# A change to a kernel

A Trainium2 kernel in raw Bass. Each change is traced through the code before it is run; then its result is given, and at the end why.

## The inputs

From the reference program:

~~~python
kernel_name = 'mk_sandwich_d1_jaxref_r8_3c449b'
_drawn_inputs = setup_inputs
def setup_inputs(seed: int=0):
    np.random.seed(seed)
    _w = jnp.asarray
    def _L0_attn_setup():
        import jax, jax.numpy as jnp
        import numpy as np
        DIM = 128
        N_HEADS = 16
        N_KV = 4
        HEAD_DIM = DIM // N_HEADS
        GROUP = N_HEADS // N_KV
        KV_DIM = N_KV * HEAD_DIM
        B, S = (2, 256)
        key = jax.random.key(seed)
        ks = jax.random.split(key, 5)
        scale = 1.0 / np.sqrt(DIM)
        return {'x': jax.random.normal(ks[0], (B, S, DIM), dtype=jnp.float32), 'W_qkv': jax.random.normal(ks[1], (DIM, DIM + 2 * KV_DIM), dtype=jnp.float32) * scale, 'b_qkv': jnp.zeros((DIM + 2 * KV_DIM,), dtype=jnp.float32), 'W_out': jax.random.normal(ks[2], (DIM, DIM), dtype=jnp.float32) * scale, 'b_out': jnp.zeros((DIM,), dtype=jnp.float32)}
    _L0_attn_in = _L0_attn_setup()
    def _L0_ffn_setup():
        import jax, jax.numpy as jnp
        import numpy as np
        THRESH_FACTOR = 0.7
        def ternary_quantize(w):
            delta = THRESH_FACTOR * jnp.mean(jnp.abs(w))
            return jnp.where(w > delta, 1.0, jnp.where(w < -delta, -1.0, 0.0)).astype(w.dtype)
        key = jax.random.key(seed)
        k1, k2, k3 = jax.random.split(key, 3)
        B, S, D_IN, D_OUT = (8, 512, 128, 128)
        inp = {'input': jax.random.normal(k1, (B, S, D_IN), dtype=jnp.float32), 'weight': jax.random.normal(k2, (D_OUT, D_IN), dtype=jnp.float32) * (1.0 / np.sqrt(D_IN)), 'alpha': jnp.ones((1,), dtype=jnp.float32), 'bias': jax.random.normal(k3, (D_OUT,), dtype=jnp.float32) * (1.0 / np.sqrt(D_IN))}
        return inp
    _L0_ffn_in = _L0_ffn_setup()
    _d = {'L0_attn_x': _L0_attn_in['x'], 'L0_attn_W_qkv': _L0_attn_in['W_qkv'], 'L0_attn_b_qkv': _L0_attn_in['b_qkv'], 'L0_attn_W_out': _L0_attn_in['W_out'], 'L0_attn_b_out': _L0_attn_in['b_out'], 'L0_ffn_weight': _L0_ffn_in['weight'], 'L0_ffn_alpha': _L0_ffn_in['alpha'], 'L0_ffn_bias': _L0_ffn_in['bias']}
    _x0 = _d['L0_attn_x']
    _d['L0_attn_x'] = jax.random.normal(jax.random.fold_in(jax.random.key(seed), 1), (32, 256, 128), dtype=_x0.dtype)
    del _x0
    return _d
def setup_inputs(seed=0):
    import zlib
    import numpy as np
    out = dict(_drawn_inputs(seed))
    spreads = {'L0_attn_b_qkv': (0.0, 0.1), 'L0_attn_b_out': (0.0, 0.1)}
    factors = {'L0_ffn_bias': 8.0}
    for name, (base, spread) in spreads.items():
        noise = np.random.default_rng([zlib.crc32(name.encode()), seed]).standard_normal(out[name].shape)
        drawn = base * np.exp(spread * noise) if base else spread * noise
        out[name] = jnp.asarray(drawn.astype(out[name].dtype))
    for name, factor in factors.items():
        out[name] = (out[name] * factor).astype(out[name].dtype)
    return out
~~~

## The kernel

This version passes the check below. Parts that the changes do not touch are left out, as marked.

~~~python
from contextlib import ExitStack
import concourse.bass as bass
from concourse import mybir
F32 = mybir.dt.float32
BF16 = mybir.dt.bfloat16
ALU = mybir.AluOpType
ACT = mybir.ActivationFunctionType
AX_X = mybir.AxisListType.X
B, S, D = 32, 256, 128
NH, NKV, HD = 16, 4, 8
G = NH // NKV
NLO = 2
BL = 64
NB = S // BL
TT = S // 128
# ... lines 16 to 29 stand in the diff
    def on(self, lag):
        return 0 <= self.t0 - lag < B
    def b(self, lag):
        return self.t0 - lag
    def n(self, lag, per, more=0):
        v = per * (self.t0 - lag) + more
        return v if self.it is None else self.it * (RING * per) + v
    def group(self, first):
        v = (self.t0 - first) // GRP
        return v if self.it is None else self.it + v
def run_steps(eng, step):
    for t in range(FIRST):
        step(Step(t))
    with eng.Fori(0, LOOPS) as it:
        for j in range(RING):
# ... lines 45 to 54 stand in the diff
        def psum(name, shape):
            return ctx.enter_context(nc.psum_tensor(name, shape, F32))
        def sem(name):
            return ctx.enter_context(nc.semaphore(name))
        wq_sb = sb("wq_sb", [D, 128], F32)
        wk_sb = sb("wk_sb", [D, 128], F32)
        wv_sb = sb("wv_sb", [D, 32], F32)
# ... lines 62 to 79 stand in the diff
        wneg = sb("wneg", [D, D], F32)
        wsum = sb("wsum", [D, 1], F32)
        delta = sb("delta", [D, 2], F32)
        weff = sb("weff", [D, D], F32)
        X = sb("X", [128, B * TT, D], F32)
        xn1 = sb("xn1", [128, TT, D], F32)
        xn1T = sb("xn1T", [128, S], F32)
        QK = sb("QK", [128, 2, S], F32)
# ... lines 88 to 104 stand in the diff
        A2 = sb("A2", [128, TT, D], F32)
        xn3 = sb("xn3", [128, TT, D], F32)
        xn3T = sb("xn3T", [128, S], F32)
        F1 = sb("F1", [128, TT, D], F32)
        F2 = sb("F2", [128, TT, D], F32)
        stats = [sb(f"stats{i}", [128, TT, 6], F32) for i in range(4)]
        mv = [sb(f"mv{i}", [128, TT, 2], F32) for i in range(4)]
        vareps = [sb(f"vareps{i}", [128, TT], F32) for i in range(4)]
        mhalf = sb("mhalf", [128, TT], F32)
        rstd = [sb(f"rstd{i}", [128, TT], F32) for i in range(4)]
        ps_st = [psum(f"ps_st{i}", [128, 2, 512]) for i in range(2)]
        ps_mx = [psum(f"ps_mx{i}", [128, 512]) for i in range(2)]
        ps_y = psum("ps_y", [128, NLO, S])
        ps_w = psum("ps_w", [128, 512])
        s_const = sem("s_const")
        s_passed = sem("s_passed")
        s_x = sem("s_x")
# ... lines 122 to 127 stand in the diff
        s_ln = [sem(f"s_ln{i}") for i in range(4)]
        s_rstd = [sem(f"s_rstd{i}") for i in range(4)]
        s_xn1 = sem("s_xn1")
        s_xt_ps = sem("s_xt_ps")
        s_xt = sem("s_xt")
# ... lines 133 to 139 stand in the diff
        s_p2 = sem("s_p2")
        s_p3 = sem("s_p3")
        s_kp = sem("s_kp")
        s_stack = [sem(f"s_stack{i}") for i in range(2)]
        s_mx_ps = sem("s_mx_ps")
        s_mx = sem("s_mx")
        s_mp = sem("s_mp")
        s_mt_ps = sem("s_mt_ps")
        s_mt = sem("s_mt")
        s_mrow = sem("s_mrow")
        s_st_ps = sem("s_st_ps")
        s_exp = sem("s_exp")
        s_pv = sem("s_pv")
# ... lines 153 to 158 stand in the diff
        s_a1 = sem("s_a1")
        s_a2 = sem("s_a2")
        s_x1 = sem("s_x1")
        s_xn3 = sem("s_xn3")
        s_x3_ps = sem("s_x3_ps")
        s_x3 = sem("s_x3")
        s_ff_ps = sem("s_ff_ps")
# ... lines 166 to 179 stand in the diff
            for back in range(1, (FFN + 1) * len(ORDER)):
                ago, k = -((at - back) // len(ORDER)), (at - back) % len(ORDER)
                lag, freed = WORK[ORDER[k]]
                if 0 <= s.t0 - ago - lag < B:
                    per = 2 if freed is s_qk else 1
                    return freed, s.n(lag, per, per * (1 - ago))
            return None, 0
        def settle(eng):
            eng.sem_inc(s_passed, 1)
        block = ctx.enter_context(nc.Block())
        @block.sync
        def _(sp):
            xv = x.rearrange("(n b) (j p) d -> n p (b j) d", b=GRP, p=128)
            ov = out.rearrange("(n b) (j p) d -> n p (b j) d", b=GRP, p=128)
            def rows(g):
                return X[:, bass.ds(g * (GRP * TT), GRP * TT), :]
            def load(g):
                sp.dma_start(rows(g), xv[bass.ds(g, 1)].rearrange("n p r d -> (n p) r d")).then_inc(s_x, 16)
# ... lines 198 to 224 stand in the diff
                    if b >= RING:
                        sp.wait_ge(s_st_ps, s.n(PROJ, CHUNKS, CHUNKS * (1 - RING)))
                    sp.dma_start(q[MAXROW:MAXROW + 2, :, :], zrow[:, :]).then_inc(s_stack[i], 16)
                    sp.wait_ge(s_p1, s.n(PROJ, 1, 1))
                    for c in (0, 1, 2):
                        sp.dma_start(q[8 * c:8 * c + 8, :, :], part1[i][:, 0, :]).then_inc(s_stack[i], 16)
                    sp.wait_ge(s_p2, s.n(PROJ, 1, 1))
                    for c in (3, 4):
# ... lines 233 to 243 stand in the diff
                    sp.dma_start(ov[bass.ds(g, 1)].rearrange("n p r d -> (n p) r d"), rows(g)).then_inc(s_store, 16)
            run_steps(sp, step)
# ... lines 246 to 256 stand in the diff
                gp.wait_ge(s_ln[k], s.n(lag, 3, 3))
                if s.b(lag) >= 1:
                    gp.wait_ge((s_xn1, s_a2, s_xn3, s_f2)[k], s.n(lag, 1))
# ... lines 260 to 281 stand in the diff
                                     ALU.subtract).then_inc(s_p3, 1)
                inverse(s, OUT, 1)
                if s.on(OUT):
                    xs = X[:, bass.ds(s.n(OUT, TT), TT), :]
                    gp.wait_ge(s_a2, s.n(OUT, 1, 1))
                    settle(gp)
# ... lines 288 to 293 stand in the diff
                    settle(gp)
                    gp.tensor_tensor(xs, xs, F2[:], ALU.add).then_inc(s_fin, 1)
            run_steps(gp, step)
        @block.scalar
        def _(act):
            def exp(s, n):
                if not s.on(ATT):
                    return
                banks = ST_CHUNKS[n][2]
                act.wait_ge(s_st_ps, s.n(ATT, CHUNKS, n + 1))
                if s.b(ATT) * CHUNKS + n >= 2:
                    act.wait_ge(s_pv, s.n(ATT, CHUNKS, n - 1))
                nc.scalar.activation(PT[n % 2][:, 0:512 * banks],
                                     ps_st[n % 2][:, 0:banks, :].rearrange("p a c -> p (a c)"),
                                     ACT.Exp, scale=SCALE).then_inc(s_exp, 1)
            def step(s):
# ... lines 310 to 328 stand in the diff
                        act.wait_ge(s_ff_ps, s.n(FFN, 1))
                    nc.scalar.copy(xn3T[:], ps_w[:, 0:S]).then_inc(s_x3, 1)
                exp(s, 1)
                if s.on(PROJ):
                    act.wait_ge(s_qk_ps, s.n(PROJ, 1, 1))
                    if s.b(PROJ) >= 1:
                        act.wait_ge(s_r1, s.n(PROJ, 1))
                    nc.scalar.activation(QK[:, 0, :], ps_w[:, 0:S], ACT.Identity, bias=bq_sb[:, 0:1]).then_inc(s_qk, 1)
                    nc.scalar.activation(QK[:, 1, :], ps_w[:, S:2 * S], ACT.Identity,
                                         bias=bk_sb[:, 0:1]).then_inc(s_qk, 1)
                for n in range(2, CHUNKS):
                    exp(s, n)
            act.wait_ge(s_const, CONST)
            run_steps(act, step)
        @block.vector
# ... lines 344 to 382 stand in the diff
            dve.wait_ge(s_wchain, 4)
            nc.vector.tensor_scalar(delta[:, 1:2], delta[:, 0:1], -1.0, None, ALU.mult).then_inc(s_wchain, 1)
            dve.wait_ge(s_wchain, 5)
            nc.vector.tensor_scalar(wabs[:], wf_sb[:], delta[:, 0:1], None, ALU.is_gt).then_inc(s_wchain, 1)
            nc.vector.tensor_scalar(wneg[:], wf_sb[:], delta[:, 1:2], None, ALU.is_lt).then_inc(s_wchain, 1)
            dve.wait_ge(s_wchain, 7)
# ... lines 389 to 394 stand in the diff
                last.then_inc(s_ln[k], 1)
                dve.wait_ge(s_ln[k], s.n(lag, 3, 1))
                if s.b(lag) >= 1:
                    dve.wait_ge((s_xn1, s_a2, s_xn3, s_f2)[k], s.n(lag, 1))
                settle(dve)
                for j in range(TT):
                    last = nc.vector.bn_aggr(mv[k][:, j, :], stats[k][:, j, :])
                last.then_inc(s_ln[k], 1)
                dve.wait_ge(s_ln[k], s.n(lag, 3, 2))
                nc.vector.tensor_scalar(vareps[k][:], mv[k][:, :, 1], EPS, None, ALU.add).then_inc(s_ln[k], 1)
            def norm(s, lag, k, src, dst, done):
                dve.wait_ge(s_rstd[k], s.n(lag, 1, 1))
                for j in range(TT):
                    last = nc.vector.tensor_scalar(dst[:, j, :], src(j), mv[k][:, j, 0:1], rstd[k][:, j:j + 1],
                                                   ALU.subtract, ALU.mult)
                last.then_inc(done, 1)
            def x_tile(s, lag):
                return lambda j: X[:, bass.ds(s.n(lag, TT, j), 1), :].rearrange("p a d -> p (a d)")
# ... lines 413 to 429 stand in the diff
                if s.on(TURN):
# ... lines 431 to 437 stand in the diff
                if s.on(PROJ):
                    if s.t0 % GRP == 0:
                        dve.wait_ge(s_x, (s.group(0) + 1) * 16)
                    spread(s, PROJ, 0, x_tile(s, PROJ))
                maxima(s, 0)
                if s.on(PROJ):
# ... lines 444 to 454 stand in the diff
                        b2 = s.b(PROJ) // 2
                        dve.wait_ge(s_stack[i], b2 * STACK if s.it is None else s.it * (2 * STACK) + b2 * STACK)
                    nc.vector.tensor_copy(part1[i][:], QK[:]).then_inc(s_p1, 1)
                maxima(s, 3)
# ... lines 459 to 472 stand in the diff
                maxima(s, 5)
                maxima(s, 6)
                if s.on(OUT):
                    dve.wait_ge(s_op_ps, s.n(OUT, 1, 1))
                    if s.b(OUT) >= 1:
                        dve.wait_ge(s_a2, s.n(OUT, 1))
                    nc.vector.tensor_tensor(A1[:], ps_w[:, 0:S].rearrange("p (j d) -> p j d", j=TT), bo_sb[:],
                                            ALU.add).then_inc(s_a1, 1)
                    dve.wait_ge(s_a1, s.n(OUT, 1, 1))
                    spread(s, OUT, 1, lambda j: A1[:, j, :])
                maxima(s, 7)
                if s.on(OUT):
                    if s.b(OUT) >= 1:
                        dve.wait_ge(s_x1, s.n(OUT, 1))
                    norm(s, OUT, 1, lambda j: A1[:, j, :], A2, s_a2)
                if s.on(PROJ):
# ... lines 489 to 497 stand in the diff
                    dve.wait_ge(s_x1, s.n(OUT, 1, 1))
                    spread(s, OUT, 2, x_tile(s, OUT))
                if s.on(FFN):
                    dve.wait_ge(s_ff_ps, s.n(FFN, 1, 1))
                    if s.b(FFN) >= 1:
                        dve.wait_ge(s_f2, s.n(FFN, 1))
                    nc.vector.tensor_tensor(F1[:], ps_w[:, 0:S].rearrange("p (j d) -> p j d", j=TT), bf_sb[:],
                                            ALU.add).then_inc(s_f1, 1)
                    dve.wait_ge(s_f1, s.n(FFN, 1, 1))
                    spread(s, FFN, 3, lambda j: F1[:, j, :])
# ... lines 508 to 512 left out
                if s.on(FFN):
                    if s.b(FFN) >= 1:
                        dve.wait_ge(s_fin, s.n(FFN, 1))
                    norm(s, FFN, 3, lambda j: F1[:, j, :], F2, s_f2)
            run_steps(dve, step)
# ... lines 518 to 527 stand in the diff
                    pe.wait_ge(sm, v)
            def st(s, n):
# ... lines 530 to 611 stand in the diff
                pv(s, 0)
                if s.on(PROJ):
                    pe.wait_ge(s_xn1, s.n(PROJ, 1, 1))
                    take(s, "x1")
                    for j in range(TT):
                        last = pe.transpose(ps_w[:, 128 * j:128 * j + 128], xn1[:, j, :], id_sb[:])
                    last.then_inc(s_xt_ps, 1)
                mx(s, 2)
                if s.on(FFN):
                    pe.wait_ge(s_xn3, s.n(FFN, 1, 1))
                    take(s, "x3")
                    for j in range(TT):
                        last = pe.transpose(ps_w[:, 128 * j:128 * j + 128], xn3[:, j, :], id_sb[:])
                    last.then_inc(s_x3_ps, 1)
                st(s, 2)
                pv(s, 1)
                if s.on(PROJ):
                    pe.wait_ge(s_xt, s.n(PROJ, 1, 1))
                    take(s, "qk")
                    pe.matmul(ps_w[:, 0:S], wq_sb[:], xn1T[:], start=True, stop=True)
                    pe.matmul(ps_w[:, S:2 * S], wk_sb[:], xn1T[:], start=True, stop=True).then_inc(s_qk_ps, 1)
                mx(s, 3)
                mx(s, 4)
                st(s, 3)
                pv(s, 2)
                if s.on(PROJ):
                    take(s, "v")
# ... lines 639 to 645 stand in the diff
                mx(s, 6)
                st(s, 4)
                pv(s, 3)
                if s.on(OUT):
                    pe.wait_ge(s_yn, s.n(OUT, 1, 1))
                    take(s, "op")
                    for j in range(TT):
                        for lo in range(NLO):
                            last = pe.matmul(ps_w[:, D * j:D * j + D], yn[:, lo, 128 * j:128 * j + 128],
                                             wo_sb[:, lo, :], start=(lo == 0), stop=(lo == NLO - 1))
                    last.then_inc(s_op_ps, 1)
# ... lines 657 to 659 left out
                if s.on(FFN):
                    pe.wait_ge(s_x3, s.n(FFN, 1, 1))
                    take(s, "ff")
                    for j in range(TT):
                        last = pe.matmul(ps_w[:, D * j:D * j + D], xn3T[:, 128 * j:128 * j + 128], weff[:],
                                         start=True, stop=True)
                    last.then_inc(s_ff_ps, 1)
# ... lines 667 to 670 left out
def kernel(**inputs):
    import numpy as np
    import concourse.bacc as bacc
    from concourse.bass_utils import run_bass_kernel_spmd
    f = np.float32
    w_qkv = np.ascontiguousarray(inputs["L0_attn_W_qkv"])
    b_qkv = np.ascontiguousarray(inputs["L0_attn_b_qkv"])
    wq = w_qkv[:, :128].reshape(D, NH, HD).transpose(0, 2, 1).reshape(D, 128)
    bq = b_qkv[:128].reshape(NH, HD).T.reshape(128, 1)
# ... lines 680 to 713 stand in the diff
    got = run_bass_kernel_spmd(nc, [arrays], core_ids=[0])
    return got.results[0]["out"]
~~~

## The check

Each version is built for the chip and then run in the instruction-level simulator with its race detector on. The run must end, and the outputs must be finite and agree with the reference within bounds. A version can fail by a data race, a semaphore race, a deadlock, NaN or inf, wrong values, a read of memory that it has not written, or a refusal by the build. The simulator fills memory that was never written with NaN and refuses most reads of bytes that still belong to an earlier tile. The race detector takes semaphore waits and drains, with what follows from them, as order. Queue order serves between TensorE's matmuls and transposes, except in the row-tile case below; on another engine it does not order a compute instruction's write after an earlier compute instruction's read, whatever the distance. It also counts as data races, when nothing orders them, two engines on one PSUM bank and 32-partition quadrant, reads included; two matmuls from different row tiles of one tiling mode into one bank and quadrant; and two Pool instructions in which different Q7 cores both read or both write the same 16 partitions, the cores being counted from each operand's start partition. A wait on an engine's compute instruction covers its earlier compute instructions. Most reads of SBUF or PSUM bytes last written under another tensor's name are refused, padding included.

## Change 1, to the kernel above

~~~diff
--- before.py
+++ after.py
@@ -16,14 +16,15 @@
 EPS = 1e-5
 SCALE = HD ** -0.5
 BIG = 1.0e30
+SLOT = G * BL
 MAXROW = 6 * HD
 RING = 4
 GRP = 4
 CHUNKS = 6
 BANKS = 10
-PROJ, MAX, TURN, ATT, OUT, FFN = range(6)
+PROJ, MAX, TURN, ATT, DIV, OUT, FFN = range(7)
 STEPS = B + FFN
-FIRST, LOOPS = 6, 6
+FIRST, LOOPS = 7, 6
 class Step:
     def __init__(self, t0, it=None):
         self.t0, self.it = t0, it
@@ -45,10 +46,14 @@
             step(Step(FIRST + j, it))
     for t in range(FIRST + RING * LOOPS, STEPS):
         step(Step(t))
-ST_CHUNKS = [(lo, blocks, banks) for lo in range(NLO) for blocks, banks in (((0,), 2), ((1, 3), 2), ((2,), 1))]
-MX_BANKS = [(lo, g, n, blocks) for lo in range(NLO)
-            for g, n, blocks in ((0, 2, (3,)), (2, 2, (3,)), (0, 2, (2, 0)), (2, 2, (2, 0)), (0, 4, (1,)))]
-def build(nc, x, wq, wk, wv, wo, bq, bk, bv, bo, wf, alpha, bf, ident, qmask, kmask, vmask, densel, out):
+ST_CHUNKS = [(lo, mats, banks) for lo in range(NLO) for mats, banks in (
+    ([(0, True, 0, 1, 0), (0, False, 1, 1, 1), (0, False, 2, 2, 2)], 2),
+    ([(3, True, 3, 1, 0), (1, True, 1, 1, 1), (1, False, 2, 2, 2)], 2),
+    ([(2, True, 2, 1, 0), (2, False, 3, 1, 1)], 1))]
+PV_CHUNKS = [[(0, 0)], [(3, 0), (1, 1)], [(2, 0)]] * NLO
+MX_BANKS = [bank for kv in range(0, NKV, 2) for bank in (
+    [(kv, 3)], [(kv + 1, 3)], [(kv, 2), (kv, 0)], [(kv + 1, 2), (kv + 1, 0)], [(kv, 1), (kv + 1, 1)])]
+def build(nc, x, wq, wk, wv, wo, bq, bk, bo, wf, alpha, bf, ident, qfix, kfix, vmask, bvw, out):
     with ExitStack() as ctx:
         def sb(name, shape, dt):
             return ctx.enter_context(nc.sbuf_tensor(name, shape, dt))
@@ -62,18 +67,18 @@
         wo_sb = sb("wo_sb", [128, NLO, D], F32)
         bq_sb = sb("bq_sb", [128, 1], F32)
         bk_sb = sb("bk_sb", [128, 1], F32)
-        bv_sb = sb("bv_sb", [128, NB * NLO, 16], F32)
-        vbias = sb("vbias", [128, NB * NLO, 16], F32)
+        bv_sb = sb("bv_sb", [128, NLO, 128], F32)
         bo_sb = sb("bo_sb", [128, TT, D], F32)
         wf_sb = sb("wf_sb", [D, D], F32)
         al_sb = sb("al_sb", [128, 1], F32)
         bf_sb = sb("bf_sb", [128, TT, D], F32)
         id_sb = sb("id_sb", [128, 128], F32)
         idb = sb("idb", [128, 128], BF16)
-        qm_sb = sb("qm_sb", [128, BL], F32)
-        km_sb = sb("km_sb", [128, 2, BL], F32)
-        vm_sb = sb("vm_sb", [128, NLO * NB, 16], F32)
-        ds_sb = sb("ds_sb", [128, 2], F32)
+        qf_sb = sb("qf_sb", [128, S], F32)
+        kf_sb = sb("kf_sb", [128, 2, S], F32)
+        qfb = sb("qfb", [128, S], BF16)
+        kfb = sb("kfb", [128, 2 * S], BF16)
+        vm_sb = sb("vm_sb", [128, 2 * NLO * NB, HD], F32)
         ones = sb("ones", [128, 128], F32)
         zrow = sb("zrow", [2, NH * S], BF16)
         wabs = sb("wabs", [D, D], F32)
@@ -88,17 +93,19 @@
         part1 = [sb(f"part1_{i}", [128, 2, S], BF16) for i in range(2)]
         part2 = [sb(f"part2_{i}", [128, 2, S], BF16) for i in range(2)]
         part3 = [sb(f"part3_{i}", [128, 2, S], BF16) for i in range(2)]
-        kparts = [sb(f"kparts_{i}", [96, 2, S], BF16) for i in range(2)]
+        kparts = [sb(f"kparts_{i}", [96, S], BF16) for i in range(2)]
         rest = sb("rest", [128, 2, S], F32)
         QS = [sb(f"QS{i}", [128, NH, S], BF16) for i in range(RING)]
         KS = [sb(f"KS{i}", [128, NKV, 2, S], BF16) for i in range(RING)]
-        VB = [sb(f"VB{i}", [128, NB * NLO, 32], F32) for i in range(RING)]
-        M = [sb(f"M{i}", [128, NLO, G, NB], F32) for i in range(2)]
-        Mp = sb("Mp", [128, 2, NLO * G * NB], BF16)
-        MpT = sb("MpT", [2 * NLO * G * NB, 128], BF16)
+        VB = [sb(f"VB{i}", [128, NB * NLO * 2, 2 * HD], F32) for i in range(RING)]
+        M = [sb(f"M{i}", [128, NKV, 2, NB], F32) for i in range(2)]
+        Mp = sb("Mp", [128, 2, NKV * 2 * NB], BF16)
+        MpT = sb("MpT", [4 * NKV, 2 * S], BF16)
         PT = [sb(f"PT{i}", [128, 1024], F32) for i in range(2)]
         Y = sb("Y", [128, NLO, S], F32)
-        den = sb("den", [128, NLO, S], F32)
+        den = sb("den", [128, NLO * S // 16], F32)
+        rec = sb("rec", [128, NLO * S // 16], F32)
+        rec_dram = nc.dram_tensor("rec_dram", [8, NLO * S], F32).ap()
         rden = sb("rden", [128, NLO, S], F32)
         yn = sb("yn", [128, NLO, S], F32)
         A1 = sb("A1", [128, TT, D], F32)
@@ -122,6 +129,9 @@
         s_store = sem("s_store")
         s_setup = sem("s_setup")
         s_setg = sem("s_setg")
+        s_fix = sem("s_fix")
+        s_fixed = sem("s_fixed")
+        s_bo = sem("s_bo")
         s_wps = sem("s_wps")
         s_wchain = sem("s_wchain")
         s_weff = sem("s_weff")
@@ -133,7 +143,6 @@
         s_qk_ps = sem("s_qk_ps")
         s_qk = sem("s_qk")
         s_v_ps = sem("s_v_ps")
-        s_v = sem("s_v")
         s_vb = sem("s_vb")
         s_p1 = sem("s_p1")
         s_r1 = sem("s_r1")
@@ -153,6 +162,7 @@
         s_y = sem("s_y")
         s_den = sem("s_den")
         s_rec = sem("s_rec")
+        s_recd = sem("s_recd")
         s_shift = sem("s_shift")
         s_yn = sem("s_yn")
         s_op_ps = sem("s_op_ps")
@@ -166,14 +176,14 @@
         s_f1 = sem("s_f1")
         s_f2 = sem("s_f2")
         s_fin = sem("s_fin")
-        consts = [(wq_sb, wq), (wk_sb, wk), (wv_sb, wv), (wo_sb, wo), (bq_sb, bq), (bk_sb, bk), (bv_sb, bv),
-                  (bo_sb, bo), (wf_sb, wf), (al_sb, alpha), (bf_sb, bf), (id_sb, ident), (km_sb, kmask),
-                  (vm_sb, vmask), (ds_sb, densel), (qm_sb, qmask)]
+        consts = [(wq_sb, wq), (wk_sb, wk), (wv_sb, wv), (wo_sb, wo), (bq_sb, bq), (bk_sb, bk), (bv_sb, bvw),
+                  (bo_sb, bo), (wf_sb, wf), (al_sb, alpha), (bf_sb, bf), (id_sb, ident), (kf_sb, kfix),
+                  (vm_sb, vmask), (qf_sb, qfix)]
         CONST = 16 * len(consts)
         STACK = 16 * 10
-        SETUP = 7
+        FIXED = 16 * 2 * RING
         WORK = {"turn": (TURN, s_mt), "x1": (PROJ, s_xt), "x3": (FFN, s_x3), "qk": (PROJ, s_qk),
-                "v": (PROJ, s_v), "op": (OUT, s_a1), "ff": (FFN, s_f1)}
+                "v": (PROJ, s_vb), "op": (OUT, s_a1), "ff": (FFN, s_f1)}
         ORDER = list(WORK)
         def last_work(s, user):
             at = ORDER.index(user)
@@ -198,27 +208,29 @@
             load(0)
             for dst, src in consts:
                 sp.dma_start(dst[:], src).then_inc(s_const, 16)
-            sp.wait_ge(s_setup, SETUP)
+            sp.wait_ge(s_fix, 2)
+            for i in range(RING):
+                sp.dma_start(QS[i][MAXROW:128], qfb[MAXROW:128, :].unsqueeze(1)
+                             .broadcast_to([128 - MAXROW, NH, S])).then_inc(s_fixed, 16)
+                sp.dma_start(KS[i][MAXROW:128].rearrange("r h v s -> r h (v s)"), kfb[MAXROW:128, :].unsqueeze(1)
+                             .broadcast_to([128 - MAXROW, NKV, 2 * S])).then_inc(s_fixed, 16)
             sp.wait_ge(s_setg, 1)
-            sp.wait_ge(s_const, CONST)
+            sp.wait_ge(s_fixed, FIXED)
             def step(s):
                 if s.on(TURN):
                     sp.wait_ge(s_mt, s.n(TURN, 1, 1))
-                    q = QS[s.b(TURN) % RING]
-                    for hi in range(2):
-                        sp.dma_start(q[MAXROW:MAXROW + 2, 8 * hi:8 * hi + 8, :],
-                                     MpT[:, 64 * hi:64 * hi + 64]).then_inc(s_mrow, 16)
+                    sp.dma_start(QS[s.b(TURN) % RING][MAXROW:MAXROW + 2, :, :], MpT[:]).then_inc(s_mrow, 16)
                 if s.t0 % GRP == 3 and s.t0 < B - 1:
                     g = s.group(3 - GRP)
                     sp.wait_ge(s_x, g * 16)
                     settle(sp)
                     load(g)
-                if s.on(OUT):
-                    sp.wait_ge(s_rec, s.n(OUT, 1, 1))
-                    settle(sp)
-                    if s.b(OUT) >= 1:
-                        sp.wait_ge(s_yn, s.n(OUT, 1))
-                    sp.dma_start(rden[0:112], den[16:128]).then_inc(s_shift, 16)
+                if s.on(DIV):
+                    sp.wait_ge(s_y, s.n(DIV, 1, 1))
+                    if s.b(DIV) >= 1:
+                        settle(sp)
+                        sp.wait_ge(s_rec, s.n(DIV, 1))
+                    sp.dma_start(den[:], Y[HD:128:2 * HD].rearrange("r a s -> r (a s)")).then_inc(s_den, 16)
                 if s.on(PROJ):
                     b = s.b(PROJ)
                     q, k, i = QS[b % RING], KS[b % RING], b % 2
@@ -233,11 +245,22 @@
                         sp.dma_start(q[8 * c:8 * c + 8, :, :], part2[i][:, 0, :]).then_inc(s_stack[i], 16)
                     sp.wait_ge(s_p3, s.n(PROJ, 1, 1))
                     sp.dma_start(q[40:48, :, :], part3[i][:, 0, :]).then_inc(s_stack[i], 16)
+                if s.on(DIV):
+                    sp.wait_ge(s_rec, s.n(DIV, 1, 1))
+                    if s.b(DIV) >= 1:
+                        settle(sp)
+                        sp.wait_ge(s_yn, s.n(DIV, 1))
+                    sp.dma_start(rec_dram.rearrange("k (c n) -> (k c) n", c=16), rec[:]).then_inc(s_recd, 16)
+                    sp.wait_ge(s_recd, s.n(DIV, 16, 16))
+                    sp.dma_start(rden[:].rearrange("r a s -> r (a s)"),
+                                 rec_dram.unsqueeze(1).broadcast_to([8, 16, NLO * S])).then_inc(s_shift, 16)
+                if s.on(PROJ):
                     sp.wait_ge(s_kp, s.n(PROJ, 1, 1))
                     for r, n in ((0, 3), (24, 2), (40, 1)):
                         sp.dma_start(k[r:r + 8 * n].rearrange("r h v s -> r (h v s)"),
-                                     kparts[i][0:32 * n]).then_inc(s_stack[i], 16)
-                if s.on(FFN) and s.t0 % GRP == 0:
+                                     kparts[i][0:32 * n].unsqueeze(1).broadcast_to([32 * n, 2, S]))\
+                          .then_inc(s_stack[i], 16)
+                if s.on(FFN) and s.b(FFN) % GRP == GRP - 1:
                     g = s.group(FFN + GRP - 1)
                     sp.wait_ge(s_fin, s.n(FFN, 1, 1))
                     settle(sp)
@@ -246,11 +269,8 @@
             sp.wait_ge(s_store, 16 * (B // GRP))
         @block.gpsimd
         def _(gp):
-            gp.memset(zrow[:], 0.0)
             gp.memset(mhalf[:], -0.5)
-            for i in range(RING):
-                last = gp.memset(KS[i][0:64], 0.0)
-            gp.memset(rden[:], 1.0).then_inc(s_setg, 1)
+            gp.memset(zrow[:], 0.0).then_inc(s_setg, 1)
             def inverse(s, lag, k):
                 if not s.on(lag):
                     return
@@ -260,22 +280,11 @@
                 gp.tensor_tensor(rstd[k][:], vareps[k][:], mhalf[:], ALU.pow).then_inc(s_rstd[k], 1)
             def step(s):
                 inverse(s, PROJ, 0)
-                if s.on(OUT):
-                    gp.wait_ge(s_y, s.n(OUT, 1, 1))
-                    if s.b(OUT) >= 1:
-                        gp.wait_ge(s_shift, s.n(OUT, 16))
-                    settle(gp)
-                    gp.tensor_scalar(den[:], Y[:], ds_sb[:, 0:1], ds_sb[:, 1:2], ALU.mult, ALU.add).then_inc(s_den, 1)
                 if s.on(PROJ):
                     gp.wait_ge(s_p1, s.n(PROJ, 1, 1))
                     if s.b(PROJ) >= 1:
                         gp.wait_ge(s_p3, s.n(PROJ, 1))
                     gp.tensor_tensor(rest[:], QK[:], part1[s.b(PROJ) % 2][:], ALU.subtract).then_inc(s_r1, 1)
-                if s.on(OUT):
-                    gp.wait_ge(s_shift, s.n(OUT, 16, 16))
-                    if s.b(OUT) >= 1:
-                        gp.wait_ge(s_op_ps, s.n(OUT, 1))
-                    gp.tensor_tensor(yn[:], Y[:], rden[:], ALU.mult).then_inc(s_yn, 1)
                 if s.on(PROJ):
                     gp.wait_ge(s_p2, s.n(PROJ, 1, 1))
                     gp.tensor_tensor(part3[s.b(PROJ) % 2][:], rest[:], part2[s.b(PROJ) % 2][:],
@@ -288,6 +297,11 @@
                     gp.tensor_tensor(xs, xs, A2[:], ALU.add).then_inc(s_x1, 1)
                 inverse(s, OUT, 2)
                 inverse(s, FFN, 3)
+                if s.on(DIV):
+                    gp.wait_ge(s_shift, s.n(DIV, 16, 16))
+                    if s.b(DIV) >= 1:
+                        gp.wait_ge(s_op_ps, s.n(DIV, 1))
+                    gp.tensor_tensor(yn[:], Y[:], rden[:], ALU.mult).then_inc(s_yn, 1)
                 if s.on(FFN):
                     xs = X[:, bass.ds(s.n(FFN, TT), TT), :]
                     gp.wait_ge(s_f2, s.n(FFN, 1, 1))
@@ -310,19 +324,21 @@
                 if s.on(TURN):
                     act.wait_ge(s_mt_ps, s.n(TURN, 1, 1))
                     if s.b(TURN) >= 1:
-                        act.wait_ge(s_mrow, s.n(TURN, 32))
-                    nc.scalar.copy(MpT[:], ps_w[0:64, 0:128]).then_inc(s_mt, 1)
-                if s.on(OUT):
-                    act.wait_ge(s_pv, s.n(OUT, CHUNKS, CHUNKS))
-                    if s.b(OUT) >= 1:
-                        act.wait_ge(s_yn, s.n(OUT, 1))
+                        act.wait_ge(s_mrow, s.n(TURN, 16))
+                    nc.scalar.copy(MpT[:].rearrange("r (n i) -> r i n", i=NB),
+                                   ps_w[0:16, :].rearrange("r (i n) -> r i n", i=NB)).then_inc(s_mt, 1)
+                if s.on(DIV):
+                    act.wait_ge(s_pv, s.n(DIV, CHUNKS, CHUNKS))
+                    if s.b(DIV) >= 1:
+                        act.wait_ge(s_yn, s.n(DIV, 1))
                     nc.scalar.copy(Y[:], ps_y[:]).then_inc(s_y, 1)
                 exp(s, 0)
                 if s.on(PROJ):
                     act.wait_ge(s_xt_ps, s.n(PROJ, 1, 1))
                     if s.b(PROJ) >= 1:
                         act.wait_ge(s_v_ps, s.n(PROJ, 1))
-                    nc.scalar.copy(xn1T[:], ps_w[:, 0:S]).then_inc(s_xt, 1)
+                    nc.scalar.copy(xn1T[:].rearrange("p (n i) -> p i n", i=NB),
+                                   ps_w[:, 0:S].rearrange("p (i n) -> p i n", i=NB)).then_inc(s_xt, 1)
                 if s.on(FFN):
                     act.wait_ge(s_x3_ps, s.n(FFN, 1, 1))
                     if s.b(FFN) >= 1:
@@ -344,39 +360,21 @@
         def _(dve):
             dve.memset(ones[:], 1.0).then_inc(s_wchain, 1)
             dve.wait_ge(s_const, CONST)
+            nc.vector.tensor_copy(qfb[:], qf_sb[:]).then_inc(s_fix, 1)
+            nc.vector.tensor_copy(kfb[:], kf_sb[:].rearrange("p v s -> p (v s)")).then_inc(s_fix, 1)
             nc.vector.tensor_copy(idb[:], id_sb[:]).then_inc(s_setup, 1)
             for i in range(RING):
-                last = nc.vector.memset(QS[i][0:64], 0.0)
-            last.then_inc(s_setup, 1)
-            for i in range(RING):
-                for h in range(NH):
-                    last = nc.vector.tensor_copy(QS[i][64:128, h, :].rearrange("p (n c) -> p n c", n=NB),
-                                                 qm_sb[64:128, :].unsqueeze(1).broadcast_to([64, NB, BL]))
-            last.then_inc(s_setup, 1)
-            dve.wait_ge(s_setg, 1)
-            for i in range(RING):
-                for h in range(NKV):
-                    for v in range(2):
-                        last = nc.vector.tensor_copy(
-                            KS[i][32:128, h, v, :].rearrange("p (n c) -> p n c", n=NB)
-                            if False else KS[i][64:128, h, v, :].rearrange("p (n c) -> p n c", n=NB),
-                            km_sb[64:128, v, :].unsqueeze(1).broadcast_to([64, NB, BL]))
-            last.then_inc(s_setup, 1)
-            for i in range(RING):
-                for h in range(NKV):
-                    for v in range(2):
-                        last = nc.vector.tensor_copy(
-                            KS[i][32:64, h, v, :].rearrange("p (n c) -> p n c", n=NB),
-                            km_sb[32:64, v, :].unsqueeze(1).broadcast_to([32, NB, BL]))
-            last.then_inc(s_setup, 1)
-            for i in range(RING):
-                last = nc.vector.tensor_copy(VB[i][:, :, 16:32], vm_sb[:])
+                last = nc.vector.tensor_copy(VB[i][:, :, HD:2 * HD], vm_sb[:])
             last.then_inc(s_setup, 1)
             nc.vector.tensor_scalar(wneg[:], wf_sb[:], -1.0, None, ALU.mult).then_inc(s_wchain, 1)
             dve.wait_ge(s_wchain, 2)
             nc.vector.tensor_tensor(wabs[:], wf_sb[:], wneg[:], ALU.max).then_inc(s_wchain, 1)
             dve.wait_ge(s_wchain, 3)
             nc.vector.reduce_sum(wsum[:], wabs[:], AX_X).then_inc(s_setup, 1)
+            dve.wait_ge(s_wps, 1)
+            for j in range(TT):
+                last = nc.vector.tensor_tensor(bo_sb[:, j, :], ps_w[:, 128:256], bo_sb[:, j, :], ALU.add)
+            last.then_inc(s_bo, 1)
             dve.wait_ge(s_wps, 1)
             nc.vector.tensor_scalar(delta[:, 0:1], ps_w[:, 0:1], 1.0 / (D * D), 0.7, ALU.mult,
                                     ALU.mult).then_inc(s_wchain, 1)
@@ -389,6 +387,7 @@
             nc.vector.tensor_tensor(wneg[:], wabs[:], wneg[:], ALU.subtract).then_inc(s_wchain, 1)
             dve.wait_ge(s_wchain, 8)
             nc.vector.tensor_scalar(weff[:], wneg[:], al_sb[:, 0:1], None, ALU.mult).then_inc(s_weff, 1)
+            dve.wait_ge(s_bo, 1)
             def spread(s, lag, k, src):
                 for j in range(TT):
                     last = nc.vector.bn_stats(stats[k][:, j, :], src(j))
@@ -413,17 +412,21 @@
             def maxima(s, n):
                 if not s.on(MAX):
                     return
-                lo, g, heads, blocks = MX_BANKS[n]
                 if n == 0 and s.b(MAX) >= 2:
                     dve.wait_ge(s_mp, s.n(MAX, 2, -2))
                 dve.wait_ge(s_mx_ps, s.n(MAX, BANKS, n + 1))
+                m = M[s.b(MAX) % 2][:].rearrange("p k g i -> p (k g) i")
+                if MX_BANKS[n][0][1] == 1:
+                    parts = [(2 * MX_BANKS[n][0][0], 4, 1)]
+                else:
+                    parts = [(2 * kv, 2, i) for kv, i in MX_BANKS[n]]
                 at = 0
-                for i in blocks:
-                    w = BL * (i + 1)
+                for pair, pairs, i in parts:
+                    w = pairs * BL * (i + 1)
                     last = nc.vector.tensor_reduce(
-                        M[s.b(MAX) % 2][:, lo, g:g + heads, i],
-                        ps_mx[n % 2][:, at:at + heads * w].rearrange("p (h t) -> p h t", h=heads), AX_X, ALU.max)
-                    at += heads * w
+                        m[:, pair:pair + pairs, i],
+                        ps_mx[n % 2][:, at:at + w].rearrange("p (h t) -> p h t", h=pairs), AX_X, ALU.max)
+                    at += w
                 last.then_inc(s_mx, 1)
             def step(s):
                 i = s.b(PROJ) % 2
@@ -431,7 +434,7 @@
                     dve.wait_ge(s_mx, s.n(TURN, BANKS, BANKS))
                     if s.b(TURN) >= 1:
                         dve.wait_ge(s_mt_ps, s.n(TURN, 1))
-                    m = M[s.b(TURN) % 2][:].rearrange("p a g i -> p (a g i)")
+                    m = M[s.b(TURN) % 2][:].rearrange("p k g i -> p (k g i)")
                     nc.vector.tensor_copy(Mp[:, 0, :], m).then_inc(s_mp, 1)
                     dve.wait_ge(s_mp, s.n(TURN, 2, 1))
                     nc.vector.tensor_tensor(Mp[:, 1, :], m, Mp[:, 0, :], ALU.subtract).then_inc(s_mp, 1)
@@ -444,11 +447,13 @@
                     if s.b(PROJ) >= 1:
                         dve.wait_ge(s_xt_ps, s.n(PROJ, 1))
                     norm(s, PROJ, 0, x_tile(s, PROJ), xn1, s_xn1)
-                if s.on(OUT):
-                    dve.wait_ge(s_den, s.n(OUT, 1, 1))
-                    nc.vector.reciprocal(den[:], den[:]).then_inc(s_rec, 1)
                 maxima(s, 1)
                 maxima(s, 2)
+                if s.on(DIV):
+                    dve.wait_ge(s_den, s.n(DIV, 16, 16))
+                    if s.b(DIV) >= 1:
+                        dve.wait_ge(s_recd, s.n(DIV, 16))
+                    nc.vector.reciprocal(rec[:], den[:]).then_inc(s_rec, 1)
                 if s.on(PROJ):
                     dve.wait_ge(s_qk, s.n(PROJ, 2, 2))
                     if s.b(PROJ) >= 2:
@@ -459,14 +464,10 @@
                 maxima(s, 4)
                 if s.on(PROJ):
                     dve.wait_ge(s_v_ps, s.n(PROJ, 1, 1))
-                    if s.b(PROJ) >= 1:
-                        dve.wait_ge(s_vb, s.n(PROJ, 1))
-                    nc.vector.tensor_tensor(vbias[:], ps_w[:, 0:128].rearrange("p (n c) -> p n c", c=16), bv_sb[:],
-                                            ALU.add).then_inc(s_v, 1)
-                    dve.wait_ge(s_v, s.n(PROJ, 1, 1))
                     if s.b(PROJ) >= RING:
                         dve.wait_ge(s_pv, s.n(PROJ, CHUNKS, CHUNKS * (1 - RING)))
-                    nc.vector.tensor_tensor(VB[s.b(PROJ) % RING][:, :, 0:16], vbias[:], vm_sb[:],
+                    nc.vector.tensor_tensor(VB[s.b(PROJ) % RING][:, :, 0:HD],
+                                            ps_w[:, 0:128].rearrange("p (n c) -> p n c", c=HD), vm_sb[:],
                                             ALU.mult).then_inc(s_vb, 1)
                     dve.wait_ge(s_r1, s.n(PROJ, 1, 1))
                     nc.vector.tensor_copy(part2[i][:], rest[:]).then_inc(s_p2, 1)
@@ -489,9 +490,7 @@
                     dve.wait_ge(s_p2, s.n(PROJ, 1, 1))
                     dve.wait_ge(s_p3, s.n(PROJ, 1, 1))
                     for p, part in enumerate((part1[i], part2[i], part3[i])):
-                        for v in range(2):
-                            last = nc.vector.tensor_copy(kparts[i][32 * p:32 * p + 32, v, :],
-                                                         part[32 * p:32 * p + 32, 1, :])
+                        last = nc.vector.tensor_copy(kparts[i][32 * p:32 * p + 32, :], part[32 * p:32 * p + 32, 1, :])
                     last.then_inc(s_kp, 1)
                 maxima(s, 8)
                 if s.on(OUT):
@@ -518,10 +517,13 @@
         @block.tensor
         def _(pe):
             pe.wait_ge(s_const, CONST)
-            pe.wait_ge(s_setup, SETUP)
+            for lo in range(NLO):
+                pe.matmul(ps_w[:, 128:256], bv_sb[:, lo, :], wo_sb[:, lo, :], start=(lo == 0), stop=(lo == NLO - 1))
+            pe.wait_ge(s_setup, 3)
             pe.wait_ge(s_wchain, 1)
             pe.matmul(ps_w[:, 0:1], ones[:], wsum[:], start=True, stop=True).then_inc(s_wps, 1)
             pe.wait_ge(s_weff, 1)
+            pe.wait_ge(s_bo, 1)
             def take(s, user):
                 sm, v = last_work(s, user)
                 if sm is not None:
@@ -530,82 +532,72 @@
                 if not s.on(ATT):
                     return
                 if n == 0:
-                    pe.wait_ge(s_mrow, s.n(ATT, 32, 32))
+                    pe.wait_ge(s_mrow, s.n(ATT, 16, 16))
                 if s.b(ATT) * CHUNKS + n >= 2:
                     pe.wait_ge(s_exp, s.n(ATT, CHUNKS, n - 1))
-                lo, blocks, banks = ST_CHUNKS[n]
-                q, k = QS[s.b(ATT) % RING], KS[s.b(ATT) % RING]
-                heads = G // banks
-                for bank in range(banks):
-                    at = 0
-                    for i in blocks:
-                        w = S - BL * i
-                        dst = ps_st[n % 2][:, bank, at:at + heads * w].rearrange("p (h s) -> p h s", h=heads)
-                        for diag in (True, False):
-                            cut = slice(0, BL) if diag else slice(BL, w)
-                            if cut.start >= w:
-                                continue
-                            for hi in range(2):
-                                h = hi * 8 + lo * G + bank * heads
-                                last = pe.matmul(dst[64 * hi:64 * hi + 64, :, cut],
-                                                 k[:, 2 * hi + lo, 0 if diag else 1, BL * i:BL * i + BL],
-                                                 q[:, h:h + heads, BL * i + cut.start:BL * i + cut.stop],
-                                                 start=True, stop=True, skip_group_check=True)
-                        at += heads * w
+                lo, mats, _ = ST_CHUNKS[n]
+                q = QS[s.b(ATT) % RING][:].rearrange("p h (s j) -> p j h s", j=NB)
+                k = KS[s.b(ATT) % RING][:].rearrange("p k v (s i) -> p k v i s", i=NB)
+                dst = ps_st[n % 2][:].rearrange("p a c -> p (a c)")
+                for i, diag, j, nj, slot in mats:
+                    for hi in range(2):
+                        h = hi * 8 + lo * G
+                        last = pe.matmul(dst[64 * hi:64 * hi + 64, SLOT * slot:SLOT * (slot + nj)],
+                                         k[:, 2 * hi + lo, 0 if diag else 1, i, :], q[:, j:j + nj, h:h + G, :],
+                                         start=True, stop=True, skip_group_check=True)
                 last.then_inc(s_st_ps, 1)
             def pv(s, n):
                 if not s.on(ATT):
                     return
-                lo, blocks, banks = ST_CHUNKS[n]
-                heads = G // banks
+                lo = ST_CHUNKS[n][0]
                 pe.wait_ge(s_exp, s.n(ATT, CHUNKS, n + 1))
                 if n == 0:
                     pe.wait_ge(s_vb, s.n(ATT, 1, 1))
                     if s.b(ATT) >= 1:
                         pe.wait_ge(s_y, s.n(ATT, 1))
                 v = VB[s.b(ATT) % RING]
-                at = 0
-                for i in blocks:
-                    w = S - BL * i
+                p = PT[n % 2][:].rearrange("p (j g s) -> p g j s", g=G, s=BL)
+                for i, slot in PV_CHUNKS[n]:
+                    at = 2 * (NLO * i + lo)
                     for g in range(G):
-                        c = 512 * (g // heads) + at + (g % heads) * w
-                        last = pe.matmul(ps_y[32 * g:32 * g + 32, lo, BL * i:S], v[:, NLO * i + lo, :],
-                                         PT[n % 2][:, c:c + w], start=(i == 0), stop=(i == 2))
-                    at += heads * w
+                        last = pe.matmul(ps_y[32 * g:32 * g + 32, lo, BL * i:S],
+                                         v[:, at:at + 2, :].rearrange("p a c -> p (a c)"),
+                                         p[:, g, slot:slot + NB - i, :], start=(i == 0), stop=(i == 2))
                 last.then_inc(s_pv, 1)
             def mx(s, n):
                 if not s.on(MAX):
                     return
-                lo, g0, heads, blocks = MX_BANKS[n]
                 b = s.b(MAX)
                 if n == 0:
                     v = (b // 2 + 1) * STACK
                     pe.wait_ge(s_stack[b % 2], v if s.it is None else s.it * (2 * STACK) + v)
                 if b * BANKS + n >= 2:
                     pe.wait_ge(s_mx, s.n(MAX, BANKS, n - 1))
-                q, k = QS[b % RING], KS[b % RING]
+                q = QS[b % RING][:].rearrange("p h s -> p (h s)")
+                k = KS[b % RING][:].rearrange("p k v (s i) -> p k v s i", i=NB)
                 at = 0
-                for i in blocks:
-                    w = BL * (i + 1)
-                    for g in range(heads):
-                        for diag in (True, False):
-                            cut = slice(BL * i, w) if diag else slice(0, BL * i)
-                            if cut.stop <= cut.start:
-                                continue
-                            for hi in range(2):
-                                last = pe.matmul(ps_mx[n % 2][64 * hi:64 * hi + 64, at + cut.start:at + cut.stop],
-                                                 q[:, hi * 8 + lo * G + g0 + g, BL * i:BL * i + BL],
-                                                 k[:, 2 * hi + lo, 0 if diag else 1, cut],
-                                                 start=True, stop=True, skip_group_check=True)
-                        at += w
+                for kv, i in MX_BANKS[n]:
+                    for pair in range(2):
+                        h = kv * G + 2 * pair
+                        queries = q[:, h * S + i:(h + 2) * S:NB]
+                        last = pe.matmul(ps_mx[n % 2][:, at:at + BL], queries, k[:, kv, 0, :, i],
+                                         start=True, stop=True, skip_group_check=True)
+                        at += BL
+                        if i:
+                            last = pe.matmul(ps_mx[n % 2][:, at:at + BL * i], queries, k[:, kv, 1, :, 0:i],
+                                             start=True, stop=True, skip_group_check=True)
+                            at += BL * i
                 last.then_inc(s_mx_ps, 1)
             def step(s):
                 st(s, 0)
                 if s.on(TURN):
                     pe.wait_ge(s_mp, s.n(TURN, 2, 2))
                     take(s, "turn")
-                    pe.matmul(ps_w[0:64, 0:128], Mp[:].rearrange("p a c -> p (a c)"), idb[:], start=True,
-                              stop=True).then_inc(s_mt_ps, 1)
+                    parts = Mp[:].rearrange("p a (c i) -> p i (a c)", i=NB)
+                    for i in range(NB):
+                        last = pe.matmul(ps_w[0:16, 128 * i:128 * i + 128], parts[:, i, :], idb[:], start=True,
+                                         stop=True, skip_group_check=True)
+                    last.then_inc(s_mt_ps, 1)
                 mx(s, 0)
                 mx(s, 1)
                 st(s, 1)
@@ -639,7 +631,7 @@
                     for i in range(NB):
                         for hi in range(2):
                             last = pe.matmul(ps_w[64 * hi:64 * hi + 64, 32 * i:32 * i + 32],
-                                             xn1T[:, BL * i:BL * i + BL], wv_sb[:], start=True,
+                                             xn1T[:, i:S:NB], wv_sb[:], start=True,
                                              stop=True, skip_group_check=True)
                     last.then_inc(s_v_ps, 1)
                 mx(s, 5)
@@ -680,34 +672,34 @@
     wk = w_qkv[:, 128:160].reshape(D, NKV, HD).transpose(0, 2, 1).reshape(D, 32)
     bk = b_qkv[128:160].reshape(NKV, HD).T.reshape(32, 1)
     wv = w_qkv[:, 160:].reshape(D, 2, NLO, HD).transpose(0, 2, 1, 3).reshape(D, 32)
-    bv = b_qkv[160:].reshape(2, NLO, HD).transpose(1, 0, 2).reshape(1, 1, 32)
     wo = np.zeros((G, 2, 2, HD, NLO, D), f)
-    wo[:, 0] = np.asarray(inputs["L0_attn_W_out"]).reshape(2, NLO, G, HD, D).transpose(2, 0, 3, 1, 4)
-    r = np.arange(128)
-    qmask = np.zeros((128, BL), f)
-    qmask[64:] = np.arange(BL)[None, :] < np.arange(BL)[:, None]
-    kmask = np.zeros((128, 2, BL), f)
-    kmask[64:, 0] = -BIG * np.eye(BL, dtype=f)
-    kmask[MAXROW:MAXROW + 2] = -1.0
-    vmask = (r[:, None] // 64 == np.arange(16)[None, :] // HD).astype(f)
-    densel = np.stack([(r // 16) % 2, 1 - (r // 16) % 2], 1).astype(f)
+    wo[:, :, 0] = np.asarray(inputs["L0_attn_W_out"]).reshape(2, NLO, G, HD, D).transpose(2, 0, 3, 1, 4)
+    bvw = np.zeros((G, 2, 2, HD, NLO, 128), f)
+    bvw[:, :, 0] = b_qkv[160:].reshape(2, NLO, HD).transpose(0, 2, 1)[None, :, :, :, None]
+    qfix = np.zeros((128, BL), f)
+    qfix[64:] = np.arange(BL)[None, :] < np.arange(BL)[:, None]
+    kfix = np.zeros((128, 2, BL), f)
+    kfix[64:, 0] = -BIG * np.eye(BL, dtype=f)
+    kfix[MAXROW:MAXROW + 2] = -1.0
+    half = (np.arange(128)[:, None] // 64 == np.arange(2)[None, :]).astype(f)
     arrays = {
         "x": inputs["L0_attn_x"],
         "wq": wq, "wk": np.tile(wk, (1, 4)), "wv": wv, "wo": wo.reshape(128, NLO, D),
-        "bq": bq, "bk": np.tile(bk, (4, 1)), "bv": np.tile(bv.reshape(1, NLO, 16), (128, NB, 1)),
+        "bq": bq, "bk": np.tile(bk, (4, 1)),
         "bo": np.broadcast_to(np.asarray(inputs["L0_attn_b_out"]), (128, TT, D)),
         "wf": np.asarray(inputs["L0_ffn_weight"]).T,
         "alpha": np.broadcast_to(np.asarray(inputs["L0_ffn_alpha"]), (128, 1)),
         "bf": np.broadcast_to(np.asarray(inputs["L0_ffn_bias"]), (128, TT, D)),
-        "ident": np.eye(128, dtype=f), "qmask": qmask, "kmask": kmask,
-        "vmask": np.broadcast_to(vmask[:, None, :], (128, NB * NLO, 16)), "densel": densel,
+        "ident": np.eye(128, dtype=f), "qfix": np.repeat(qfix, NB, 1), "kfix": np.repeat(kfix, NB, 2),
+        "vmask": np.broadcast_to(half[:, None, :, None], (128, NB * NLO, 2, HD)).reshape(128, -1, HD),
+        "bvw": bvw.reshape(128, NLO, 128),
     }
     arrays = {f"in_{k}": np.ascontiguousarray(v) for k, v in arrays.items()}
     nc = bacc.Bacc("TRN2", target_bir_lowering=False, num_devices=1)
     args = [nc.dram_tensor(k, v.shape, mybir.dt.from_np(v.dtype), kind="ExternalInput").ap()
             for k, v in arrays.items()]
-    names = ["x", "wq", "wk", "wv", "wo", "bq", "bk", "bv", "bo", "wf", "alpha", "bf", "ident", "qmask", "kmask",
-             "vmask", "densel"]
+    names = ["x", "wq", "wk", "wv", "wo", "bq", "bk", "bo", "wf", "alpha", "bf", "ident", "qfix", "kfix", "vmask",
+             "bvw"]
     args = dict(zip(arrays, args))
     o = nc.dram_tensor("out", (B, S, D), F32, kind="ExternalOutput").ap()
     build(nc, *[args[f"in_{k}"] for k in names], o)
~~~

### Trace

1. Hunks in order.
   - `PROJ..FFN = range(7)`, `FIRST, LOOPS = 7, 6`, `SLOT`: a DIV stage is added and `STEPS` is 38.
   - `ST_CHUNKS`, `PV_CHUNKS`, `MX_BANKS`: new tilings of `ps_st`, `ps_y`, `ps_mx`.
   - SBUF: `bv_sb`, `qf_sb`, `kf_sb`, `qfb`, `kfb`, `kparts`, `VB`, `M`, `Mp`, `MpT`, `den`, `rec`, plus DRAM `rec_dram`.
   - Semaphores: `s_fix`, `s_fixed`, `s_bo`, `s_recd` in; `s_v` out; `s_vb` frees `ps_w`.
   - SP: fixed-row DMAs, one `s_mrow` DMA, den/rec/rden DMAs, broadcast K DMAs, new store condition.
   - Pool: KS and rden memsets and the `den` arithmetic go; `yn` moves late.
   - ScalarE: interleaved copies to `MpT` and `xn1T`.
   - VectorE: setup shortened, including removal of `dve.wait_ge(s_setg, 1)`; bias fold into `bo_sb`; new maxima, reciprocal and VB write.
   - TensorE: bias matmuls, new `st`, `pv`, `mx`, four turn matmuls.
   - Host arrays follow.

2. Step numbering. Python steps are 0..6, loop steps 7..30, tail 31..37. At t0=7, FFN has b=1, so all stages are on, and at t=30 PROJ has b=30<32. `last_work` for "turn" at t0=7 steps back to "ff" with 7-1-6=0, which is on. Loads: t=3 gives group (3+1)//4=1, t=7 gives 2, t=27 gives 7, and t=31 fails `s.t0 < B - 1`. Stores: b(FFN)=3 at t=9 gives group 0 and `s_fin` 4; t=29 gives 5; t=33 and t=37 give 6 and 7. The final wait of 16*8 is met.

3. Fixed rows. `s_fix` reaches 2 from the two VectorE copies. SP then issues 8 DMAs, and 16*2*4=128=`FIXED`. Rows 48..127 come from them; rows 0..47 come from part and kparts DMAs. Could `zrow` into rows 48:50 overtake the fixed write? `sp.wait_ge(s_fixed, FIXED)` precedes `step`. TensorE sees the fixed rows through `s_stack`, whose DMAs are issued after that wait. STACK: 1+3+2+1+3=10.

4. Interleaving. `xn1T` column 4n+i holds token 64i+n. Queries `q[:, h*S+i:(h+2)*S:NB]` are 128 columns over two heads, so output partition is 64*member+n. `mx` bank widths: (kv,3) gives 2*(64+192)=512; (kv,2),(kv,0) gives 384+128=512; (kv,1),(kv+1,1) gives 4*128=512. There are ten banks. `maxima` uses the same widths, and its four-pair form covers kv and kv+1 in written order. The max ignores the inner key order.

5. Turn. `parts[:, i, :]` merges a (stride 32) and c (8 of stride 4), giving 16 columns. Output is `ps_w[0:16, 128i:128i+128]`, one bank in all, and each matmul overwrites its own columns. `MpT[r, 4n+i]` flattens 16*512=8192 elements onto 2*16*256, row a, head 2*pair+member. ScalarE waits `s_mrow` ≥ 16b before overwriting `MpT`, and TensorE waits 16(b+1). One DMA per batch meets each value.

6. `st`. Chunk 0 fills slots 0, 1, 2-3 with j=0,1,2,3; chunk 1 fills slot 0 with i=3 and slots 1..3 with i=1; chunk 2 fills slots 0,1. Slots are 256 fp32, so the two-slot matmul at 512..1023 is exactly one bank. The moving pattern has three free dims, j, h, s, of 512 elements. Output is written flat while the operand is not; element counts agree, and the printed code does not show a shape check. `exp` reads 1024 or 512 columns, all written.

7. `pv`. `p[:, g, slot:slot+NB-i, :]` is (4-i)*64 columns against `ps_y[..., BL*i:S]`. Order i=0,3,1,2: i=0 starts over all 256 columns and the rest accumulate. `lo=1` starting in the same bank clears the bits of finished `lo=0`, which receives no more adds. Stationary columns 32 = hi*16 + (8 values, 8 mask), so the denominators stand in rows 8..15 of each 16.

8. DIV chain for batch b at step b+4. ScalarE waits `s_pv` 6(b+1) and `s_yn` b, then writes Y. SP waits `s_y` b+1 and `s_rec` b, then fills `den` from rows 8,24,..,120: 8*512=128*32. VectorE waits `s_den` 16(b+1) and `s_recd` 16b before `rec`. SP waits `s_rec` b+1, `s_yn` b, writes `rec_dram`, and waits `s_recd` 16(b+1) before reading it back, as the Trainium skill's DMA page requires for dependent DMAs. The broadcast gives row k to partitions 16k..16k+15. Is `rec_dram` rewritten during the previous read? `s_yn` ≥ b follows `s_shift` 16b. Pool's `yn` waits `s_shift` 16(b+1) and `s_op_ps` b, the reader of the previous `yn`; `s_shift` also carries the order after the Y copy.

9. Deadlock search. Pool at step t reaches `yn` after `inverse(FFN,3)`, which needs TensorE's "ff" of step t. TensorE's "op" at step t needs `yn` of step t-1. ScalarE's Y copy at t needs `yn` of t-1. VectorE blocks on `s_den` after maxima 2; that needs Y, which precedes `exp(s,0)`. SP reaches the rec DMA after `s_p3`, whose producers do not need `s_shift`. No cycle appears among the printed lines. The tail of the TensorE step is left out.

10. V and bias. `ps_w[:, 0:128]` as 16 groups of 8 matches (i, lo, hi); `vm_sb` is [128,16,8] with the same hi order. The product has one PSUM input. Setup counts: `idb`, VB tail, `wsum` make 3, the value TensorE waits. The value bias folds to `bo + bv·W_out`, valid as normalised weights sum to one. `s_wps` covers both earlier bias matmuls; TensorE waits `s_bo` and `s_weff` before reusing `ps_w`.

11. Removed `dve.wait_ge(s_setg, 1)`. Formerly it ordered Pool's `gp.memset(mhalf[:], -0.5)` before its first `pow`, through `s_ln[0]`. Now VectorE's first `s_ln[0]` follows `s_const`, `s_bo` and `s_x` only, and none comes from Pool. Remaining order is Pool's queue: memset `mhalf`, memset `zrow`, then `pow`. Each core writes and reads its own 16 partitions of `mhalf`; the skill's GPSIMD page names stale reads for partitions written by a different core. A whole memset stands between them, and this is a read after a write, not the write-after-read that the check excludes. The concern is not closed by a semaphore, but no stated rule makes it a race.

12. Removed SP `s_const` wait: SP reads no constant tile afterwards. VectorE, ScalarE and TensorE keep theirs. Pool reads none.

13. Space: the additions (about 5.5 KiB) nearly cancel against the removals, and PSUM stays at 4+2+1+1=8 banks.

14. Weighing. Layout, counts and the DIV chain close. The riskiest new access is the DRAM round trip, closed by `sp.wait_ge(s_recd, s.n(DIV, 16, 16))`. The residual doubt is the first `mhalf` read, a possible data race, and the flat outputs of `st` and `pv`. The forecast is a pass.

Verdict before the run: it passes the check (chance of passing: 69 in 100).

### Result

The version failed with a data race.

~~~text
RaceCondition: Single-core race (core 0)
READ(mhalf) without proper synchronization with prior op WRITE(mhalf) which is Pool instruction #5, but this READ is only synchronized with Pool instructions through #4.
Prior Instruction I-488 :  PL Memset out=[dt.float32@mhalf_set:[[2, 128], [1, 2]]] mode=Const constant=3204448256 
Current Instruction I-491 :  PL TensorTensor wait:S[s_ln0]>=3 out=[dt.float32@rstd0_set:[[2, 128], [1, 2]]] in=[dt.float32@vareps0_set:[[2, 128], [1, 2]], dt.float32@mhalf_set:[[2, 128], [1, 2]]] op=AluOpType.pow  update:S[s_rstd0]++1
~~~

## Trying a fix

Step 11 names this pair but wrongly clears it: I-488, Pool #5, writes `mhalf`; I-491's `pow` waits only on `s_ln0`, covering Pool through #4. Pool must wait for the memset's completion; its own `s_setg` supplies that without stalling VectorE's setup. `zrow`'s reader, SP, already waits.

~~~diff
--- before.py
+++ after.py
@@ -272,4 +272,5 @@
             gp.memset(mhalf[:], -0.5)
             gp.memset(zrow[:], 0.0).then_inc(s_setg, 1)
+            gp.wait_ge(s_setg, 1)
             def inverse(s, lag, k):
                 if not s.on(lag):
~~~

The `zrow` memset carries `s_setg` and follows the `mhalf` memset, so the new wait covers both writes before any `pow`. One increment meets both this wait and SP's, and neither memset waits on anything, so no cycle arises. The remaining risk is a fault that the early stop hid, in the DRAM round trip, the new layouts or the last steps. Chance of passing: 83 in 100.

The patched version passed the check.

The run confirms that the `mhalf` order was the fault that stopped the check; the patched version was not run on a chip. The patch cures it with a real wait. It orders a little more than `pow` needs, since Pool also waits out the `zrow` memset once, before its first step. Change 1 stays whole. Putting back `dve.wait_ge(s_setg, 1)` should also serve, untried.

## Why change 1 failed

The check's own text decides: waits and drains make order, and queue order serves TensorE. Before the change, `s_setg` went from Pool's last setup memset to VectorE and came back with `s_ln[0]`, and a wait on an engine's compute instruction covers its earlier compute instructions.

Harm on a chip is not run and unclear: each Q7 core reads what it wrote. The Trainium skill's GPSIMD page warns of partitions written by a different core.

The trace in hindsight. Step 11 found the deleted wait, the reader and the missing semaphore path, then dropped them: "this is a read after a write, not the write-after-read that the check excludes". It assumed that queue order serves a Pool read after a write unless excluded. Between compute instructions, the check grants queue order only to TensorE's matmuls and transposes, except in the row-tile case; the write-after-read clause grants nothing to other engines. "No stated rule makes it a race" was thus false. The printed lines decided it: the removed `dve.wait_ge(s_setg, 1)` and an `inverse` whose first trip waits only for `s_ln[k]`. Step 14 then weighed this as residual doubt. The "only" in step 11's list of what VectorE's first `s_ln[0]` follows is also false: VectorE waits for `s_wps` and `s_wchain` before it too, though neither carries order from Pool.

Step 13 is also wrong. With `qf_sb` and `kf_sb` counted as growth of `qm_sb` and `km_sb`, the additions per partition come to 5248 bytes (about 5.1 KiB) and the removals to 3464, a net growth of 1784 bytes, so they do not nearly cancel. No space fault followed, and the patched version passed.

To carry over. When setup work moves off an engine and its wait goes too, list which later semaphores carried that wait's order back to the engine that raised it. For this check, a constant that Pool writes once in its setup and reads itself needs such a path, a wait of Pool's own or a drain before its first Pool reader; the same holds on the other engines to which the check does not grant queue order.
